# Modulated transformer block: causal attention and routed mixture-of-experts feed-forward

A Trainium2 kernel in raw Bass, and a series of changes to it. Each change is traced through the code, then its result is given.

The kernel runs one transformer block over `B` = 8 sequences of 512 tokens: a modulated layer norm, 16-head causal attention in `G` = 4 groups of four heads, and a routed feed-forward. `walk` gives every engine the tasks of a `PROLOGUE` and then of iterations 0 to 8, in an order that `slots` makes for that engine, so that the attention of one sequence overlaps the feed-forward of the previous one. In attention, `s1` puts scores into two alternating `s1_bank` banks, `dve` reduces them to `row_max`, and the maxima return as three BF16 rows of `q_stack` against rows of minus one in `k_stack`. The `s2` matmul then yields scores minus the row maximum, which `act` exponentiates into `probs`. All ordering between engines comes from explicit semaphores whose targets are mostly computed from the iteration, group and unit.

## The inputs

The reference program's inputs, by name, type and shape:

~~~text
L0_attn_x: float32 [8, 512, 128]
L0_attn_Wq: float32 [128, 128]
L0_attn_bq: float32 [128]
L0_attn_Wk: float32 [128, 128]
L0_attn_bk: float32 [128]
L0_attn_Wv: float32 [128, 128]
L0_attn_bv: float32 [128]
L0_attn_Wo: float32 [128, 128]
L0_attn_bo: float32 [128]
L0_attn_gamma: float32 [128]
L0_attn_beta: float32 [128]
L0_ffn_router: float32 [128, 8]
L0_ffn_experts_gate: float32 [8, 128, 64]
L0_ffn_experts_up: float32 [8, 128, 64]
L0_ffn_experts_down: float32 [8, 64, 128]
L0_ffn_shared_gate: float32 [128, 128]
L0_ffn_shared_up: float32 [128, 128]
L0_ffn_shared_down: float32 [128, 128]
L0_c: float32 [8, 128]
L0_wmod: float32 [128, 768]
~~~

## The kernel

This version passes the check below. Parts that the changes do not touch are left out, as marked.

~~~python
from contextlib import ExitStack
import numpy as np
import concourse.bass as bass
from concourse import mybir
F32 = mybir.dt.float32
BF16 = mybir.dt.bfloat16
ALU = mybir.AluOpType
ACT = mybir.ActivationFunctionType
AX_X = mybir.AxisListType.X
P = 128
B = 8
T = 512
TT = T // P
C = 128
H = 16
DH = C // H
GH = 4
G = H // GH
PARTS = 3
KROWS = PARTS * PARTS * DH
MROWS = KROWS + PARTS
SROWS = PARTS * DH
E = 8
DE = 64
FB = E * DE // P
MB = FB + 1
VC = 32
EPS = 1e-5
SCALE = DH ** -0.5
NEXT_UP = 1.1 * 2.0 ** -24
MASKED = -3.0e38
S1_UNITS = ([(h, 1, 3) for h in range(GH)] + [(h, 1, 2) for h in range(GH)]
            + [(0, 2, 1), (2, 2, 1)] + [(0, 4, 0)])
S2_UNITS = ([[(h, 0)] for h in range(GH)] + [[(h, 3), (h, 1)] for h in range(GH)]
            + [[(0, 2), (1, 2)], [(2, 2), (3, 2)]])
U1, U2 = len(S1_UNITS), len(S2_UNITS)
P_AT = {0: 0, 3: 512, 1: 640, 2: 1024}
P_LEN = 1280
PV_ORDER = [(0, 1), (1, 2), (3, 2), (2, 3)]
SELECT_AFTER = (3, 7, 9)
SELECTS = len(SELECT_AFTER)
EXTRA = {
    0: {0: [("xin", "next"), ("xs", "next")], 2: [("mod0", "first"), ("uev", "")], 3: [("xn", "next")],
        4: [("xres", "prev")], 6: [("o", "")], 8: [("wdb", "prev")], 10: [("msplit", "cur"), ("xt", "next")],
        13: [("max", "cur")]},
    1: {0: [("q", "next")], 2: [("uev", "")], 3: [("mod1", "first"), ("k", "next")],
        5: [("o", "")], 7: [("stack", "next"), ("ot", "prev")],
        8: [("y", "prev"), ("ystat", "prev"), ("mod2", "first")], 9: [("yn", "prev"), ("mod3", "first")],
        10: [("msplit", "cur")], 11: [("x2", "prev"), ("mod4", "first"), ("centre0", "first")], 12: [("max", "cur")],
        13: [("x2stat", "prev")], 14: [("v", "next")]},
    2: {0: [("x2n", "prev"), ("centre1", "first")], 2: [("uev", ""), ("x2t", "prev")],
        5: [("g0", "prev"), ("lg", "prev"), ("route", "prev"), ("prob", "prev")],
# ... lines 53 to 61 left out
LAST = ["y", "ystat", "yn", "x2", "x2stat", "x2n", "x2t", "lg", "route", "prob", "above", "rank",
        "g0", "u0", "g1", "g2", "u1", "g3", "ct", "u2", "c0", "g4", "c1", "u3", "u4", "c2", "c3",
        "down0", "down1", "down2", "down3", "down4", "fin"]
PV_STEPS = [13, 1, 2, 2]
STEPS = 15
S1_STEPS = [0, 0, 2, 2, 3, 5, 5, 7, 8, 9, 10]
S2_STEPS = [4, 6, 6, 8, 8, 9, 10, 10, 12, 13]
LATER = {
# ... lines 70 to 78 left out
def numbered(name):
    return (name[:-1], int(name[-1])) if name[-1].isdigit() and name != "x2" else (name, 0)
# ... lines 81 to 85 left out
    def put(s, k, rank, name, a):
        at = STEPS * s + k + later.get((s, name, a), 0)
        out.append((min(at, STEPS * G - 1), rank, len(out), (s, name, a)))
# ... lines 89 to 111 left out
PROLOGUE = [(0, *numbered(name)) for name in (
    "xin", "xs", "cond", "xn", "late", "xt", "gates0", "q", "gates1", "k", "gates2", "stack", "v", "gates3")]
KINDS = {-1: PROLOGUE, 0: slots(False, True, True), **{b: slots(True, True, True) for b in range(1, B - 1)},
         B - 1: slots(True, True, False), B: slots(True, False, False)}
LOOP = (1, B - 1)
MISC_TASKS = ("o", "ot", "y", "x2t", "lg", "ct", "c", "xt", "q", "k", "v", "max")
def misc_uses(kind):
    return [x for x in KINDS[kind] if x[1] in MISC_TASKS]
def s_of(it, task):
    return next(s for s, name, _ in KINDS[it if isinstance(it, int) else 1] if name == task)
def misc_at(it, task):
    before = len(misc_uses(-1))
    if isinstance(it, int) and it <= 0:
        return (before if it == 0 else 0) + misc_uses(it).index(task)
    before += len(misc_uses(0))
    each = len(misc_uses(1))
    if isinstance(it, int) and it >= LOOP[1]:
        before += (LOOP[1] - 1) * each + (len(misc_uses(B - 1)) if it == B else 0)
        return before + misc_uses(it).index(task)
    return it * each + (before - each + misc_uses(1).index(task))
def v_use(b):
    return misc_at(b - 1, (s_of(b - 1, "v"), "v", 0))
def need(eng, sem, value):
    if not isinstance(value, int) or value > 0:
        eng.wait_ge(sem, value)
def need_all(eng, const, *waits):
    waits = [(m, v if isinstance(v, int) else eng.to_reg(v)) for m, v in waits]
    eng.wait_ge(*const)
    for m, v in waits:
        need(eng, m, v)
def walk(eng, engine, run):
    for task in PROLOGUE:
        run(-1, *task)
    for task in slots(False, True, True, engine):
        run(0, *task)
    for it in range(*LOOP):
        for task in slots(True, True, True, engine):
            run(it, *task)
    for task in slots(True, True, False, engine):
        run(B - 1, *task)
    for task in slots(True, False, False, engine):
        run(B, *task)
def block_kernel(nc, x, Wq, bq, Wk, bk, Wv, bv, Wo, bo, gamma, beta, router, w_gate, w_up, w_down,
                 sh_gate, sh_up, sh_down, cond, wmod, out):
    q_scr = nc.dram_tensor("q_scr", [P, PARTS, T], BF16, kind="Internal").ap()
    k_scr = [nc.dram_tensor(f"k_scr{r}", [P, PARTS, T], BF16, kind="Internal").ap()
             for r in range(PARTS)]
    with ExitStack() as ctx:
        def sb(name, shape, dt=F32):
            return ctx.enter_context(nc.sbuf_tensor(name, shape, dt))
        def bank(name):
            return ctx.enter_context(nc.psum_tensor(name, [P, 512], F32))
        def sem(name):
            return ctx.enter_context(nc.semaphore(name))
# ... lines 166 to 172 left out
        wd = sb("wd", [P, MB, C])
        w_router = sb("w_router", [P, P])
        bq_col, bk_col = sb("bq_col", [P, 1]), sb("bk_col", [P, 1])
        bv_col, bv_rep = sb("bv_col", [P, 1]), sb("bv_rep", [P, P])
        wo_sum, wo_mean, bo_sum, bo_mean = (sb(x, [P, 1]) for x in ("wo_sum", "wo_mean", "bo_sum", "bo_mean"))
        bo_row, gamma_row, beta_row = (sb(x, [P, C]) for x in ("bo_row", "gamma_row", "beta_row"))
        wmod_sb = sb("wmod_sb", [P, 6 * C])
        cond_sb, cond_t, cond_s = (sb(x, [B, P]) for x in ("cond_sb", "cond_t", "cond_s"))
        cond_T = sb("cond_T", [P, B])
        cond_rep = sb("cond_rep", [P, B, P])
        mod_cols = sb("mod_cols", [P, 4, B])
        gate_a, gate_b = sb("gate_a", [P, B, C]), sb("gate_b", [P, B, C])
        gate_sign, gate_abs = sb("gate_sign", [P, B, C]), sb("gate_abs", [P, B, C])
        gamma_a, beta_a = sb("gamma_a", [P, B, C]), sb("beta_a", [P, B, C])
        ident, ident_bf = sb("ident", [P, P]), sb("ident_bf", [P, P], BF16)
        causal = sb("causal", [P, P], BF16)
        pick = sb("pick", [P, FB, 2, DE], BF16)
        neg_half = sb("neg_half", [P, TT])
        zero_row = sb("zero_row", [1, 512], BF16)
        x_in, x_n = sb("x_in", [P, TT, C]), sb("x_n", [P, TT, C])
        h1T = sb("h1T", [P, T])
        q_parts, k_parts = sb("q_parts", [P, PARTS, T], BF16), sb("k_parts", [P, PARTS, T], BF16)
        q_rest, k_rest = sb("q_rest", [P, T]), sb("k_rest", [P, T])
        q_stack, k_stack = sb("q_stack", [P, H, T], BF16), sb("k_stack", [P, H, T], BF16)
        v_aug = [sb(f"v_aug{i}", [P, TT, H, VC]) for i in range(2)]
        row_max = [sb(f"row_max{i}", [P, PARTS, GH, TT]) for i in range(2)]
        max_rows = sb("max_rows", [PARTS * GH * TT, P], BF16)
        probs = [sb(f"probs{i}", [P, GH, P_LEN]) for i in range(2)]
        u_sb = sb("u_sb", [P, T])
        denom = sb("denom", [P, TT * GH])
        o_tok = sb("o_tok", [P, TT, C])
        oT = sb("oT", [P, T])
        x_res, y_sb, x2, x2_n = (sb(x, [P, TT, C]) for x in ("x_res", "y_sb", "x2", "x2_n"))
        h2T = sb("h2T", [P, T])
        stats = {k: sb(f"stats_{k}", [P, TT, 6]) for k in ("x", "x2")}
        mean_var = {k: sb(f"mean_var_{k}", [P, TT, 2]) for k in ("x", "x2")}
        var_eps = {k: sb(f"var_eps_{k}", [P, TT]) for k in ("x", "y", "x2")}
        rstd = {k: sb(f"rstd_{k}", [P, TT]) for k in ("x", "y", "x2")}
        y_sq, square = sb("y_sq", [P, TT]), sb("square", [P, TT, C])
        wd_b = sb("wd_b", [P, MB, C])
        lmax, esum, erec = (sb(x, [P, TT]) for x in ("lmax", "esum", "erec"))
        logit, expo, rank, coef, coef_rest = (
            sb(x, [P, TT, E]) for x in ("logit", "expo", "rank", "coef", "coef_rest"))
        prob = sb("prob", [P, TT, 2 * E])
        above = sb("above", [P, TT, E, E])
        coef_parts = sb("coef_parts", [P, TT, P], BF16)
        coef_T = sb("coef_T", [P, T], BF16)
        tanh_sb, silu_sb = sb("tanh_sb", [P, T]), sb("silu_sb", [P, T])
        hidden = sb("hidden", [P, MB, T])
        coef_sb = sb("coef_sb", [P, T])
        out_sb = sb("out_sb", [P, TT, C])
        qkv_in = sem("qkv_in")
        rows_in = sem("rows_in")
        ffn_in = sem("ffn_in")
# ... lines 227 to 250 left out
            sem(x) for x in ("x2_stats", "x2_mv", "x2_ve", "x2_rstd", "x2_norm"))
        y_scaled, x2_ready = sem("y_scaled"), sem("x2_ready")
        lmax_ready, expo_ready = sem("lmax_ready"), sem("expo_ready")
        route_step, coef_ready, coef_step, coef_split = (
            sem(x) for x in ("route_step", "coef_ready", "coef_step", "coef_split"))
        weighted = sem("weighted")
        gate_written, tanh_ready, gate_read = sem("gate_written"), sem("tanh_ready"), sem("gate_read")
        up_written, up_read = sem("up_written"), sem("up_read")
        down_written, stored = sem("down_written"), sem("stored")
        block = ctx.enter_context(nc.Block())
        QKV_DMAS, ROW_DMAS, FFN_DMAS = 5, 4, 11
        Q_DMAS = 2 * PARTS
        SCR_DMAS = 1 + 1 + 2 * (PARTS - 1)
        GATE_USES = MB + 1
        ROUTE_STEPS = 6
        def tok(dram, b):
            return dram[b].rearrange("(t p) c -> p t c", p=P)
        def upper(ap):
            return ap.bitcast(BF16)[..., 1::2]
        def over_tiles(row):
            return row.unsqueeze(1).to_broadcast([P, TT, C])
        def first(it):
            return isinstance(it, int) and it == -1
        def last(it):
            return isinstance(it, int) and it == B
        def gate_of(it, a):
            return s1_bank[0] if last(it) and a % 2 else gate_bank
        def up_of(it, a):
            return s1_bank[1] if last(it) and a % 2 else up_bank
        def silu_of(it, a):
            return coef_sb if last(it) and a % 2 else silu_sb
        def down_of(it):
            return s2_bank[0] if last(it) else gate_bank
        @block.sync
        def _(sp):
# ... lines 286 to 288 left out
            for dst, src in ((wq, Wq), (wk, Wk), (wv, Wv)):
                sp.dma_start(dst[:, :], src).then_inc(qkv_in, 16)
            sp.dma_start(bq_col[:, :], bq.unsqueeze(1)).then_inc(qkv_in, 16)
            sp.dma_start(bk_col[:, :], bk.unsqueeze(1)).then_inc(qkv_in, 16)
            def load_stacks(it, g, written=scr_written):
                need(sp, s2_written, it * (G * U2) + U2 * (g + 1 - G))
                need(sp, written, it * (16 * SCR_DMAS) + 16 * SCR_DMAS)
                heads = slice(GH * g, GH * g + GH)
                for r in range(PARTS):
                    rows = slice(SROWS * r, SROWS * (r + 1))
                    for stack, scr in ((q_stack, q_scr), (k_stack, k_scr[r])):
                        src = scr.rearrange("(h d) s t -> (d s) h t", d=DH)
                        sp.dma_start(stack[rows, heads, :], src[:, heads, :]).then_inc(stacked[g], 16)
            def run(it, s, name, a):
# ... lines 303 to 305 left out
                if name == "stack":
# ... lines 307 to 309 left out
                    for rows, done in (((slice(0, P // G), first_written), (slice(P // G, P), scr_written))
# ... lines 311 to 315 left out
                        for r in range(1, PARTS):
                            sp.dma_start(k_scr[r][rows, 0:PARTS - r, :], k_parts[rows, r:PARTS, :]).then_inc(done, 16)
                            sp.dma_start(k_scr[r][rows, PARTS - r:PARTS, :], k_parts[rows, 0:r, :]).then_inc(done, 16)
                        if done is first_written:
                            sp.wait_ge(minus_ones, 1)
# ... lines 321 to 327 left out
                if name == "max":
                    sp.wait_ge(misc_read, misc_at(it, (s, "max", 0)) + 1)
                    sp.dma_start(q_stack[KROWS:MROWS, GH * s:GH * s + GH, :].rearrange("p h (b t) -> p (h b) t", t=P),
                                 max_rows[:, :]).then_inc(max_landed, 16)
                if name == "fin":
                    sp.wait_ge(gate_read, it * GATE_USES)
                    sp.dma_start(tok(out, it - 1), out_sb[:, :, :]).then_inc(stored, 16)
            def has_next(it):
                return not isinstance(it, int) or it < B - 1
            walk(sp, "sp", run)
            sp.wait_ge(stored, 16 * B)
        @block.gpsimd
        def _(pool):
            nc.gpsimd.memset(ident[:, :], 0.0)
            nc.gpsimd.memset(neg_half[:, :], -0.5)
            nc.gpsimd.memset(zero_row[:, :], 0.0)
            nc.gpsimd.memset(ident_bf[:, :], 0.0)
            nc.gpsimd.memset(w_router[:, :], 0.0)
            nc.gpsimd.memset(causal[:, :], 0.0).then_inc(const_step, 1)
            pool.wait_ge(const_step, 1)
            for m in (ident, ident_bf):
                final = nc.gpsimd.affine_select(out=m[:, :], in_=m[:, :], compare_op=ALU.not_equal, fill=1.0,
                                               base=0, pattern=[[-1, P]], channel_multiplier=1)
            final = nc.gpsimd.affine_select(out=causal[:, :], in_=causal[:, :], compare_op=ALU.is_ge, fill=MASKED,
                                           base=0, pattern=[[-1, P]], channel_multiplier=1)
            final.then_inc(const_done, 1)
            def late_constants():
                nc.gpsimd.memset(pick[:, :, :, :], 0.0)
                nc.gpsimd.memset(coef_parts[:, :, :], 0.0)
                for va in v_aug:
                    final = nc.gpsimd.memset(va[:, :, :, :], 0.0)
                final.then_inc(const_step, 1)
                pool.wait_ge(const_step, 2)
                for va in v_aug:
                    final = nc.gpsimd.memset(va[:, :, :, DH:DH + 1], 1.0)
                final.then_inc(const_step, 1)
                for part in range(PARTS):
                    pool.wait_ge(const_step, 3 + part)
                    nc.gpsimd.affine_select(out=pick[:, :, :, :], in_=pick[:, :, :, :], compare_op=ALU.not_equal,
                                            fill=1.0, base=-part * E, pattern=[[-2, FB], [-1, 2], [0, DE]],
                                            channel_multiplier=1).then_inc(const_step, 1)
                pool.wait_ge(const_step, 3 + PARTS)
            def inv_std(key, mv_sem, ve_sem, rstd_sem, b1):
                need_all(pool, (const_done, 1), (mv_sem, b1))
                nc.gpsimd.tensor_scalar(var_eps[key][:, :], mean_var[key][:, :, 1], EPS, None, ALU.add).then_inc(ve_sem, 1)
                pool.wait_ge(ve_sem, b1)
                nc.gpsimd.tensor_tensor(rstd[key][:, :], var_eps[key][:, :], neg_half[:, :], ALU.pow).then_inc(rstd_sem, 1)
            def split_rest(it, name, parts, rest, second, done):
                need_all(pool, (const_done, 1), (misc_read, misc_at(it, name) + 1), (scr_written, it * (16 * SCR_DMAS) + 16 * SCR_DMAS))
                nc.gpsimd.tensor_scalar(parts[:, 1, :], rest[:, :], 1.0, None, ALU.mult).then_inc(second, 1)
                pool.wait_ge(second, it + 2)
                nc.gpsimd.tensor_tensor(parts[:, 2, :], rest[:, :], parts[:, 1, :], ALU.subtract).then_inc(done, 1)
            def run(it, s, name, a):
                if name == "xs":
# ... lines 382 to 398 left out
                if name == "c" and not last(it):
                    pool.wait_ge(misc_read, misc_at(it, (s, "c", a)) + 1)
                    pool.wait_ge(up_read, it * MB + (a + 1 - MB))
                    nc.gpsimd.tensor_tensor(hidden[:, a, :], hidden[:, a, :], coef_sb[:, :], ALU.mult).then_inc(weighted, 1)
                if name == "q" and not first(it):
                    split_rest(it, (s, "q", 0), q_parts, q_rest, q_second, q_split)
# ... lines 405 to 442 left out
        def _(act):
# ... lines 444 to 451 left out
            for dst, experts, shared in ((wg, w_gate, sh_gate), (wu, w_up, sh_up)):
                act.dma_start(dst[:, 0:FB * P].rearrange("p (e d) -> p e d", e=E),
                              experts.rearrange("e h d -> h e d")).then_inc(ffn_in, 16)
                act.dma_start(dst[:, FB * P:MB * P], shared).then_inc(ffn_in, 16)
            for m in range(FB):
                act.dma_start(wd[:, m, :], w_down[2 * m:2 * m + 2].rearrange("e d h -> (e d) h")).then_inc(ffn_in, 16)
# ... lines 458 to 460 left out
            def part_first(it, name, col, parts, first):
                act.wait_ge(misc_written, misc_at(it, name) + 1)
                need(act, scr_written, it * (16 * SCR_DMAS) + 16 * SCR_DMAS)
                nc.scalar.activation(parts[:, 0, :], misc[:, :], ACT.Identity, bias=col[:, 0:1]).then_inc(first, 1)
            def run(it, s, name, a):
# ... lines 466 to 468 left out
                if name == "xt":
                    act.wait_ge(misc_written, misc_at(it, (s, "xt", 0)) + 1)
                    nc.scalar.activation(h1T[:, :], misc[:, :], ACT.Identity, scale=mod_cols[:, 1, it + 1].unsqueeze(1),
                                         bias=mod_cols[:, 0, it + 1].unsqueeze(1)).then_inc(misc_read, 1)
                if name == "q":
                    part_first(it, (s, "q", 0), bq_col, q_parts, q_first)
                if name == "k":
                    part_first(it, (s, "k", 0), bk_col, k_parts, k_first)
                if name == "v":
                    act.wait_ge(misc_written, misc_at(it, (s, "v", 0)) + 1)
                    need(act, pv_done, it * G)
                    if first(it):
                        act.wait_ge(const_step, 3)
                    nc.scalar.activation(v_aug[(it + 1) % 2][:, :, :, 0:DH],
                                         misc[:, :].rearrange("p (t h d) -> p t h d", t=TT, h=H),
                                         ACT.Copy).then_inc(misc_read, 1)
                if name == "s2":
# ... lines 486 to 493 left out
                    else:
                        dst = pr[:, h:h + 2, P_AT[2]:P_AT[2] + 256]
                        src = src.rearrange("p (a b) -> p a b", a=2)
                    nc.scalar.activation(dst, src, ACT.Exp, scale=SCALE).then_inc(exp_done, 1)
                if name == "uev":
                    act.wait_ge(pv_done, it * G + (s - 1))
# ... lines 500 to 505 left out
                if name == "max":
                    k = misc_at(it, (s, "max", 0)) + 1
                    act.wait_ge(misc_written, k)
                    need(act, max_landed, it * (16 * G) + 16 * s)
                    nc.scalar.activation(max_rows[:, :], misc_bf[0:PARTS * GH * TT, 0:P], ACT.Copy).then_inc(misc_read, 1)
                if name == "ot":
                    act.wait_ge(misc_written, misc_at(it, (s, "ot", 0)) + 1)
                    nc.scalar.activation(oT[:, :], misc[:, :], ACT.Copy).then_inc(misc_read, 1)
                if name == "x2t":
                    act.wait_ge(misc_written, misc_at(it, (s, "x2t", 0)) + 1)
                    nc.scalar.activation(h2T[:, :], misc[:, :], ACT.Identity, scale=mod_cols[:, 3, it - 1].unsqueeze(1),
                                         bias=mod_cols[:, 2, it - 1].unsqueeze(1)).then_inc(misc_read, 1)
                if name == "ystat":
                    act.wait_ge(misc_read, misc_at(it, (s_of(it, "y"), "y", 0)) + 1)
                    for t in range(TT):
                        final = nc.scalar.activation(square[:, t, :], y_sb[:, t, :], ACT.Square, accum_out=y_sq[:, t:t + 1])
                    final.then_inc(y_squares, 1)
                if name == "route":
                    act.wait_ge(misc_read, misc_at(it, (s_of(it, "lg"), "lg", 0)) + 1)
                    nc.scalar.activation(expo[:, :, :], logit[:, :, :], ACT.Exp).then_inc(expo_ready, 1)
                if name == "ct":
                    act.wait_ge(misc_written, misc_at(it, (s, "ct", 0)) + 1)
                    nc.scalar.activation(coef_T[:, :], misc_bf[:, 0:T], ACT.Copy).then_inc(misc_read, 1)
                if name == "c" and not last(it):
                    act.wait_ge(misc_written, misc_at(it, (s, "c", a)) + 1)
                    need(act, weighted, it * FB + (a - FB))
                    nc.scalar.activation(coef_sb[:, :], misc[:, :], ACT.Copy).then_inc(misc_read, 1)
                if name == "g":
                    act.wait_ge(gate_written, it * MB + (a + 1 - MB))
                    if a > 0:
                        act.wait_ge(gate_read, it * GATE_USES + (a - GATE_USES))
                    nc.scalar.activation(tanh_sb[:, :], gate_of(it, a)[:, :], ACT.Tanh, scale=0.5).then_inc(tanh_ready, 1)
            walk(act, "act", run)
        @block.vector
        def _(dve):
            nc.vector.memset(k_stack[64:MROWS, :, :].rearrange("p h t -> p (h t)").bitcast(F32),
                             float(np.array([0xBF80BF80], np.uint32).view(np.float32)[0])).then_inc(minus_ones, 1)
            def condition():
                dve.wait_ge(ct_step, 1)
                nc.vector.scalar_tensor_tensor(cond_s[:, :], cond_t[:, :], 1.0, cond_sb[:, :], ALU.add,
                                               ALU.mult).then_inc(ct_step, 1)
                dve.wait_ge(cond_mm, 1)
                nc.vector.tensor_scalar(cond_T[:, :], pv_bank[:, 0:B], 0.5, None, ALU.mult).then_inc(ct_step, 1)
                dve.wait_ge(cond_mm, 2)
                nc.vector.tensor_copy(mod_cols[:, 0::2, :], up_bank[:, 0:2 * B].rearrange("p (j b) -> p j b", j=2)).then_inc(ct_step, 1)
                nc.vector.tensor_scalar(mod_cols[:, 1::2, :], up_bank[:, 2 * B:4 * B].rearrange("p (j b) -> p j b", j=2),
                                        1.0, None, ALU.add).then_inc(ct_step, 1)
                dve.wait_ge(ct_step, 5)
                nc.vector.tensor_copy(cond_rep[:, :, :], cond_T[:, :].unsqueeze(2).to_broadcast([P, B, P])).then_inc(ct_step, 1)
            def gates(i):
                dve.wait_ge(cond_mm, 3 + i)
                gate, banks = ((gate_a, s1_bank), (gate_b, s2_bank))[i // 2]
                half = B // 2
                nc.vector.tensor_copy(gate[:, half * (i % 2):half * (i % 2 + 1), :],
                                      banks[i % 2][:, 0:half * C].rearrange("p (b c) -> p b c", b=half)).then_inc(gates_read, 1)
            def modulation(i):
# ... lines 562 to 566 left out
                if i in (0, 2):
                    nc.vector.tensor_scalar(gate_sign[:, :, :], gate[:, :, :], 0.0, 2.0, ALU.is_ge, ALU.mult).then_inc(ct_step, 1)
                    dve.wait_ge(ct_step, at + 1)
                    nc.vector.tensor_scalar(gate_sign[:, :, :], gate_sign[:, :, :], -1.0, None, ALU.add).then_inc(ct_step, 1)
                if i in (1, 3):
                    nc.vector.tensor_tensor(gate_abs[:, :, :], gate[:, :, :], gate_sign[:, :, :], ALU.mult).then_inc(ct_step, 1)
# ... lines 573 to 575 left out
                if i == 4:
# ... lines 577 to 580 left out
                    nc.vector.tensor_tensor(beta_a[:, :, :], gate_a[:, :, :],
                                            beta_row[:, :].unsqueeze(1).to_broadcast([P, B, C]), ALU.mult).then_inc(vec_setup, 1)
                    dve.wait_ge(vec_setup, 1)
            def centre(i):
                if i == 0:
                    dve.wait_ge(ffn_in, 16 * FFN_DMAS)
                    nc.vector.reduce_sum(wo_sum[:, :], wo[:, :], AX_X).then_inc(centred, 1)
                    nc.vector.reduce_sum(bo_sum[:, :], bo_row[:, :], AX_X).then_inc(centred, 1)
                    nc.vector.tensor_copy(bv_rep[:, :], bv_col[:, 0:1].to_broadcast([P, P]))
                    dve.wait_ge(centred, 2)
# ... lines 591 to 595 left out
                if i == 1:
                    dve.wait_ge(bias_mm, 1)
                    nc.vector.tensor_tensor(bo_row[:, :], gate_bank[:, 0:C], bo_row[:, :], ALU.add).then_inc(centred, 1)
            def layer_stats(key, src, st_sem, mv_sem, b1):
                for t in range(TT):
                    final = nc.vector.bn_stats(stats[key][:, t, :], src[:, t, :])
                final.then_inc(st_sem, 1)
                need_all(dve, (const_done, 1), (st_sem, b1))
                for t in range(TT):
                    final = nc.vector.bn_aggr(mean_var[key][:, t, :], stats[key][:, t, :])
                final.then_inc(mv_sem, 1)
            def normalise(key, dst, src, rstd_sem, norm_sem, b1):
                dve.wait_ge(rstd_sem, b1)
                for t in range(TT):
                    final = nc.vector.tensor_scalar(dst[:, t, :], src[:, t, :], mean_var[key][:, t, 0:1],
                                                   rstd[key][:, t:t + 1], ALU.subtract, ALU.mult)
                final.then_inc(norm_sem, 1)
# ... lines 613 to 625 left out
            def run(it, s, name, a):
# ... lines 627 to 635 left out
                if name == "centre":
                    centre(a)
                if name == "xn" and first(it):
                    normalise("x", x_n, x_in, x_rstd, x_norm, 1)
                if name == "q":
                    rest_of(it, name, bq_col, q_parts, q_rest, q_first, q_split)
                if name == "k":
                    rest_of(it, name, bk_col, k_parts, k_rest, k_first, k_split)
                if name == "s1":
                    u = U1 * s + a
                    h, nh, qt = S1_UNITS[a]
                    dve.wait_ge(s1_written, it * (G * U1) + (u + 1))
                    if a == 0:
                        need(dve, max_landed, it * (16 * G) + 16 * (s - 1))
                    w = P * (qt + 1)
                    nc.vector.reduce_max(row_max[s % 2][:, 0, h:h + nh, qt],
                                         s1_bank[u % 2][:, 0:nh * w].rearrange("p (h k) -> p h k", h=nh),
                                         AX_X).then_inc(s1_reduced, 1)
                if name == "msplit":
                    z = row_max[s % 2][:, :, :, :].rearrange("p k h t -> p k (h t)")
                    n2 = it * (G * 2) + 2 * s
                    dve.wait_ge(s1_reduced, it * (G * U1) + U1 * (s + 1))
                    nc.vector.tensor_tensor(z[:, 1, :], z[:, 0, :], upper(z[:, 0, :]), ALU.subtract).then_inc(max_step, 1)
                    dve.wait_ge(max_step, n2 + 1)
                    nc.vector.tensor_tensor(z[:, 2, :], z[:, 1, :], upper(z[:, 1, :]), ALU.subtract).then_inc(max_step, 1)
                if name == "o":
                    g = (s - 2) % G
                    dve.wait_ge(misc_written, misc_at(it, (s, "o", 0)) + 1)
                    if g == 0 and not (isinstance(it, int) and it == 0):
                        dve.wait_ge(misc_written, misc_at(it, (s_of(it, "ot"), "ot", 0)) + 1)
                    view = misc[:, :].rearrange("p (c v) -> p c v", v=VC)
                    nc.vector.reciprocal(denom[:, :].unsqueeze(2), view[:, :, DH:DH + 1]).then_inc(denom_ready, 1)
                    dve.wait_ge(denom_ready, it * G + (s - 1))
                    nc.vector.tensor_tensor(
# ... lines 670 to 673 left out
                if name == "y":
                    k = misc_at(it, (s, "y", 0)) + 1
                    dve.wait_ge(misc_written, k)
                    if it == 1:
                        dve.wait_ge(centred, 7)
                    nc.vector.tensor_tensor(y_sb[:, :, :], misc_tok, over_tiles(bo_row[:, :]), ALU.add).then_inc(misc_read, 1)
                if name == "yn":
                    dve.wait_ge(y_rstd, it)
# ... lines 682 to 685 left out
                if name == "x2":
                    dve.wait_ge(y_scaled, it)
                    dve.wait_ge(xres_ready, it)
                    nc.vector.tensor_tensor(x2[:, :, :], y_sb[:, :, :], x_res[:, :, :], ALU.add).then_inc(x2_ready, 1)
                if name == "x2stat":
                    dve.wait_ge(x2_ready, it)
# ... lines 692 to 694 left out
                if name == "route":
                    dve.wait_ge(misc_written, misc_at(it, (s_of(it, "lg"), "lg", 0)) + 1)
                    lg = misc_tok[:, :, 0:E]
                    nc.vector.reduce_max(lmax[:, :], lg, AX_X).then_inc(lmax_ready, 1)
                    dve.wait_ge(lmax_ready, it)
                    nc.vector.tensor_tensor(logit[:, :, :], lg, lmax[:, :].unsqueeze(2).to_broadcast([P, TT, E]),
                                            ALU.subtract).then_inc(misc_read, 1)
                if name == "prob":
                    r0 = it * ROUTE_STEPS - ROUTE_STEPS
                    dve.wait_ge(expo_ready, it)
                    nc.vector.reduce_sum(esum[:, :], expo[:, :, :], AX_X).then_inc(route_step, 1)
                    dve.wait_ge(route_step, r0 + 1)
                    nc.vector.reciprocal(erec[:, :], esum[:, :]).then_inc(route_step, 1)
# ... lines 708 to 711 left out
                    nc.vector.scalar_tensor_tensor(prob[:, :, E:2 * E], prob[:, :, 0:E], NEXT_UP, prob[:, :, 0:E],
                                                   ALU.mult, ALU.add).then_inc(route_step, 1)
                if name == "above":
                    r0 = it * ROUTE_STEPS - ROUTE_STEPS
# ... lines 716 to 740 left out
                if name == "fin":
                    need(dve, stored, it * 16 - 16)
                    dve.wait_ge(down_written, it)
                    nc.vector.tensor_tensor(out_sb[:, :, :], down_of(it)[:, :].rearrange("p (t c) -> p t c", t=TT),
                                            x2[:, :, :], ALU.add).then_inc(gate_read, 1)
            walk(dve, "dve", run)
        @block.tensor
        def _(pe):
            def condition():
                pe.wait_ge(const_done, 1)
                pe.wait_ge(ct_step, 2)
                nc.tensor.transpose(pv_bank[:, 0:B], cond_s[:, :], ident[0:B, 0:B]).then_inc(cond_mm, 1)
                pe.wait_ge(ct_step, 3)
                for i, j in enumerate((0, 3, 1, 4)):
                    final = nc.tensor.matmul(up_bank[:, B * i:B * (i + 1)], wmod_sb[:, C * j:C * (j + 1)], cond_T[:, :],
                                            start=True, stop=True)
                final.then_inc(cond_mm, 1)
            def gates(i):
                pe.wait_ge(ct_step, 6)
                half = B // 2
                for b in range(half):
                    last_mm = nc.tensor.matmul((s1_bank, s2_bank)[i // 2][i % 2][:, C * b:C * (b + 1)],
                                               cond_rep[:, half * (i % 2) + b, :],
                                               wmod_sb[:, C * (2, 5)[i // 2]:C * ((2, 5)[i // 2] + 1)],
                                               start=True, stop=True)
                last_mm.then_inc(cond_mm, 1)
            def take_misc(it, task):
                need(pe, misc_read, misc_at(it, task))
            def transposes(dst, src, idn):
                for t in range(TT):
                    final = nc.tensor.transpose(dst[:, P * t:P * (t + 1)], src(t), idn[:, :])
                return final
            def run(it, s, name, a):
# ... lines 774 to 777 left out
                if name == "centre" and a == 1:
                    pe.wait_ge(centred, 6)
                    nc.tensor.matmul(gate_bank[:, 0:C], bv_rep[:, :], wo[:, :], start=True, stop=True).then_inc(bias_mm, 1)
                if name == "v" and isinstance(it, int) and it == 0:
                    pe.wait_ge(ffn_in, 16 * FFN_DMAS)
                    pe.wait_ge(const_step, 3 + PARTS)
                if name == "q" and isinstance(it, int):
                    pe.wait_ge(qkv_in, 16 * QKV_DMAS)
# ... lines 786 to 789 left out
                if name in ("q", "k"):
                    take_misc(it, (s, name, 0))
                    nc.tensor.matmul(misc[:, :], (wq if name == "q" else wk)[:, :], h1T[:, :],
                                     start=True, stop=True).then_inc(misc_written, 1)
                if name == "v":
                    take_misc(it, (s, "v", 0))
                    for t in range(TT):
                        final = nc.tensor.matmul(misc_tok[:, t, :], h1T[:, P * t:P * (t + 1)], wv[:, :],
                                                start=True, stop=True)
                    final.then_inc(misc_written, 1)
                if name == "s1":
                    u = U1 * s + a
                    h0, nh, qt = S1_UNITS[a]
                    if a == 0:
                        if isinstance(it, int) and it == 0 and s == 0:
                            pe.wait_ge(gates_read, 4)
                        pe.wait_ge(stacked[s], it * (16 * Q_DMAS) + 16 * Q_DMAS)
                    need(pe, s1_reduced, it * (G * U1) + (u - 1))
                    w = P * (qt + 1)
                    dst = s1_bank[u % 2]
                    for i in range(nh):
                        h = GH * s + h0 + i
                        nc.tensor.matmul(dst[:, w * i:w * (i + 1)], q_stack[0:KROWS, h, P * qt:P * (qt + 1)],
                                         k_stack[0:KROWS, h, 0:w], start=True, stop=False)
                        final = nc.tensor.matmul(dst[:, w * (i + 1) - P:w * (i + 1)], ident_bf[:, :], causal[:, :],
                                                start=False, stop=True)
                    final.then_inc(s1_written, 1)
                if name == "s2":
                    u = U2 * (s - 1) + a
                    g = (s - 1) % G
                    if a == 0:
                        pe.wait_ge(max_landed, it * (16 * G) + 16 * s)
                    need(pe, exp_done, it * (G * U2) + (u - 1))
                    dst, at = s2_bank[u % 2], 0
                    for h, j in S2_UNITS[a]:
                        w = T - P * j
                        hh = GH * g + h
                        final = nc.tensor.matmul(dst[:, at:at + w], k_stack[0:MROWS, hh, P * j:P * (j + 1)],
                                                q_stack[0:MROWS, hh, P * j:T], start=True, stop=True)
                        at += w
                    final.then_inc(s2_written, 1)
# ... lines 831 to 844 left out
                if name == "max":
                    need_all(pe, (const_done, 1), (max_step, it * (G * 2) + 2 * (s + 1)), (misc_read, misc_at(it, (s, "max", 0))))
                    nc.tensor.transpose(misc_bf[0:PARTS * GH * TT, 0:P],
                                        upper(row_max[s % 2][:, :, :, :].rearrange("p k h t -> p (k h t)")),
                                        ident_bf[:, :]).then_inc(misc_written, 1)
                if name == "o":
                    pe.wait_ge(u_ready, it * G + (s - 1))
# ... lines 852 to 874 left out
                if name == "ct":
                    pe.wait_ge(coef_split, it)
                    take_misc(it, (s, "ct", 0))
                    transposes(misc_bf, lambda t: coef_parts[:, t, :], ident_bf).then_inc(misc_written, 1)
                if name == "g":
                    if a == 0:
# ... lines 881 to 923 left out
_INS = ["L0_attn_x", "L0_attn_Wq", "L0_attn_bq", "L0_attn_Wk", "L0_attn_bk", "L0_attn_Wv", "L0_attn_bv",
# ... lines 925 to 927 left out
def kernel(**inputs):
# ... lines 929 to 933 left out
    for name in _INS:
        a = np.ascontiguousarray(inputs[name])
        arrays[f"in_{name}"] = a
        args.append(nc.dram_tensor(f"in_{name}", a.shape, mybir.dt.from_np(a.dtype), kind="ExternalInput").ap())
    args.append(nc.dram_tensor("out_x", (B, T, C), F32, kind="ExternalOutput").ap())
# ... lines 939 to 942 left out
~~~

## The check

Each version is built for the chip and then run in the instruction-level simulator with its race detector on. The run must end, and the outputs must be finite and agree with the reference within bounds. A version can fail by a data race (a PSUM bank conflict among them), a semaphore race, a deadlock, NaN or inf, wrong values, a read of memory that it has not written, or a refusal by the build. The simulator fills memory that was never written with NaN and refuses most reads of bytes that still belong to an earlier tile.

## Change 1, to the kernel above

~~~diff
--- before.py
+++ after.py
@@ -185,7 +185,7 @@
         gate_sign, gate_abs = sb("gate_sign", [P, B, C]), sb("gate_abs", [P, B, C])
         gamma_a, beta_a = sb("gamma_a", [P, B, C]), sb("beta_a", [P, B, C])
         ident, ident_bf = sb("ident", [P, P]), sb("ident_bf", [P, P], BF16)
-        causal = sb("causal", [P, P], BF16)
+        causal_row, masked = sb("causal_row", [P, T]), sb("masked", [P, T])
         pick = sb("pick", [P, FB, 2, DE], BF16)
         neg_half = sb("neg_half", [P, TT])
         zero_row = sb("zero_row", [1, 512], BF16)
@@ -343,12 +343,12 @@
             nc.gpsimd.memset(zero_row[:, :], 0.0)
             nc.gpsimd.memset(ident_bf[:, :], 0.0)
             nc.gpsimd.memset(w_router[:, :], 0.0)
-            nc.gpsimd.memset(causal[:, :], 0.0).then_inc(const_step, 1)
+            nc.gpsimd.memset(causal_row[:, :], 0.0).then_inc(const_step, 1)
             pool.wait_ge(const_step, 1)
             for m in (ident, ident_bf):
                 final = nc.gpsimd.affine_select(out=m[:, :], in_=m[:, :], compare_op=ALU.not_equal, fill=1.0,
                                                base=0, pattern=[[-1, P]], channel_multiplier=1)
-            final = nc.gpsimd.affine_select(out=causal[:, :], in_=causal[:, :], compare_op=ALU.is_ge, fill=MASKED,
+            final = nc.gpsimd.affine_select(out=causal_row[:, T - P:T], in_=causal_row[:, T - P:T], compare_op=ALU.is_ge, fill=MASKED,
                                            base=0, pattern=[[-1, P]], channel_multiplier=1)
             final.then_inc(const_done, 1)
             def late_constants():
@@ -809,10 +809,8 @@
                     dst = s1_bank[u % 2]
                     for i in range(nh):
                         h = GH * s + h0 + i
-                        nc.tensor.matmul(dst[:, w * i:w * (i + 1)], q_stack[0:KROWS, h, P * qt:P * (qt + 1)],
-                                         k_stack[0:KROWS, h, 0:w], start=True, stop=False)
-                        final = nc.tensor.matmul(dst[:, w * (i + 1) - P:w * (i + 1)], ident_bf[:, :], causal[:, :],
-                                                start=False, stop=True)
+                        final = nc.tensor.matmul(dst[:, w * i:w * (i + 1)], q_stack[0:KROWS, h, P * qt:P * (qt + 1)],
+                                                k_stack[0:KROWS, h, 0:w], start=True, stop=True)
                     final.then_inc(s1_written, 1)
                 if name == "s2":
                     u = U2 * (s - 1) + a
~~~

The change drops the `causal` matmul from each `s1` unit, so `reduce_max` reads unmasked scores, and replaces `causal` with a `causal_row` that `pool` fills and a `masked` that nothing uses. Two things are to be checked: whether a `row_max` taken over future keys too is still a shift that leaves every softmax row finite with a nonzero denominator, and whether no reader of `causal` remains.

For a unit `(h, nh, qt)` the matmul and `reduce_max` both cover w = 128 · (qt + 1) key columns. `s2` pairs key tile j with queries `P * j:T`, so every score it forms has its key inside that range. After the rows of minus one in `k_stack` subtract the maximum, no exponent is above zero by more than rounding, and every `ACT.Exp` is finite.

The shift is common to a row and cancels through the `reciprocal` written to `denom`. A denominator vanishes only where a future key of the diagonal tile beats every allowed key by at least about 87 after `SCALE` = 0.354, a raw gap near 246. Raw scores are eight-term products of projected, layer-normalised tokens; with features of order one they are of order ten. `s2` itself never carried the mask, so the masking of `probs` is untouched.

Four printed lines name `causal`: its declaration, memset, select and `s1` matmul. Three now name `causal_row` and the fourth is deleted. `const_step` and `const_done` still get one increment each there, and `s1_written` one per unit.

Verdict: it passes the check.

Result: the version passed the check.

## Change 2, on top of change 1

~~~diff
--- before.py
+++ after.py
@@ -185,7 +185,7 @@
         gate_sign, gate_abs = sb("gate_sign", [P, B, C]), sb("gate_abs", [P, B, C])
         gamma_a, beta_a = sb("gamma_a", [P, B, C]), sb("beta_a", [P, B, C])
         ident, ident_bf = sb("ident", [P, P]), sb("ident_bf", [P, P], BF16)
-        causal_row, masked = sb("causal_row", [P, T]), sb("masked", [P, T])
+        causal_row = sb("causal_row", [P, T])
         pick = sb("pick", [P, FB, 2, DE], BF16)
         neg_half = sb("neg_half", [P, TT])
         zero_row = sb("zero_row", [1, 512], BF16)
@@ -648,9 +648,12 @@
                     if a == 0:
                         need(dve, max_landed, it * (16 * G) + 16 * (s - 1))
                     w = P * (qt + 1)
-                    nc.vector.reduce_max(row_max[s % 2][:, 0, h:h + nh, qt],
-                                         s1_bank[u % 2][:, 0:nh * w].rearrange("p (h k) -> p h k", h=nh),
-                                         AX_X).then_inc(s1_reduced, 1)
+                    for i in range(nh):
+                        final = nc.vector.tensor_tensor_reduce(
+                            out=s1_bank[u % 2][:, w * i:w * (i + 1)], in0=s1_bank[u % 2][:, w * i:w * (i + 1)],
+                            in1=causal_row[:, T - w:T], scale=1.0, scalar=MASKED, op0=ALU.add, op1=ALU.max,
+                            accum_out=row_max[s % 2][:, 0, h + i, qt].unsqueeze(1))
+                    final.then_inc(s1_reduced, 1)
                 if name == "msplit":
                     z = row_max[s % 2][:, :, :, :].rearrange("p k h t -> p k (h t)")
                     n2 = it * (G * 2) + 2 * s
~~~

The change replaces the `reduce_max` of each `s1` unit with one `tensor_tensor_reduce` per head, which adds `causal_row`, writes the sum back into `s1_bank` and puts the maximum in `row_max`; `masked` goes. Two things are to be checked: whether the in-place writes to `s1_bank` are ordered against the matmuls by `s1_written` and `s1_reduced`, and whether `causal_row` is complete before `dve` first reads it.

PE writes unit u into `s1_bank[u % 2]` once `s1_reduced` counts u - 1, so unit u - 2, that bank's previous user, has been reduced. `dve` starts unit u once `s1_written` counts u + 1. The increment sits on `final`, the last of nh instructions in a queue that the Trainium skill's PSUM page calls strict FIFO. Head i owns columns `w * i:w * (i + 1)` and its own `row_max` element, so neighbouring instructions overlap nowhere. The same page permits one PSUM input and a 4-byte PSUM output. The next matmul has `start=True` and overwrites the sums.

`causal_row` is zero in columns 0 to 383 and holds the mask in 384 to 511, so `T - w:T` puts the mask on the unit's last 128 keys. Its select increments `const_done`, for which PE's `condition` waits before its first `cond_mm` increment. The first `s1` matmul waits for `gates_read` at 4, and the fourth `gates` for `cond_mm` at 6, which is all of 2 + 4. `dve` reads `causal_row` only behind that matmul's `s1_written`.

Verdict: it passes the check.

Result: the version passed the check.

## Change 3, on top of change 2

~~~diff
--- before.py
+++ after.py
@@ -185,7 +185,7 @@
         gate_sign, gate_abs = sb("gate_sign", [P, B, C]), sb("gate_abs", [P, B, C])
         gamma_a, beta_a = sb("gamma_a", [P, B, C]), sb("beta_a", [P, B, C])
         ident, ident_bf = sb("ident", [P, P]), sb("ident_bf", [P, P], BF16)
-        causal_row = sb("causal_row", [P, T])
+        causal_row, masked = sb("causal_row", [P, T]), sb("masked", [P, T])
         pick = sb("pick", [P, FB, 2, DE], BF16)
         neg_half = sb("neg_half", [P, TT])
         zero_row = sb("zero_row", [1, 512], BF16)
@@ -650,7 +650,7 @@
                     w = P * (qt + 1)
                     for i in range(nh):
                         final = nc.vector.tensor_tensor_reduce(
-                            out=s1_bank[u % 2][:, w * i:w * (i + 1)], in0=s1_bank[u % 2][:, w * i:w * (i + 1)],
+                            out=masked[:, w * i:w * (i + 1)], in0=s1_bank[u % 2][:, w * i:w * (i + 1)],
                             in1=causal_row[:, T - w:T], scale=1.0, scalar=MASKED, op0=ALU.add, op1=ALU.max,
                             accum_out=row_max[s % 2][:, 0, h + i, qt].unsqueeze(1))
                     final.then_inc(s1_reduced, 1)
~~~

The change declares `masked` again and sends the elementwise output of `tensor_tensor_reduce` there instead of back into `s1_bank`. Two things are to be checked: whether the writes of consecutive `s1` units to the same columns of `masked` are ordered as the race detector requires, and whether nothing needs the masked scores in `s1_bank` once `row_max` is written.

`S1_UNITS` begins with `(0, 1, 3)` and `(1, 1, 3)`. Both have nh = 1 and w = 512, so units 0 and 1 each write `masked[:, 0:512]`. On `dve`, unit 0 waits for `s1_written` at 1 and unit 1 for `s1_written` at 2. The second count comes from PE's unit 1, whose own gate is `s1_reduced` at u - 1 = 0, and `need` issues no wait for 0. That matmul fills `s1_bank[1]` and can finish while unit 0 is still being reduced. No semaphore value that unit 1 observes therefore includes the completion of unit 0, and the two writes of `masked` are unordered. Later units of a group get no more from PE's gate, which covers reductions through u - 2, never u - 1.

`s1_bank` holds nothing needed later. `msplit` takes `row_max`, and the bank's next `s1` matmul has `start=True`.

The Trainium skill's VectorE page says the drain between operations is no data-visibility fence, so queue order supplies no missing wait. `masked` is only ever written, so a chip would not be harmed; the detector's rule is what breaks, at the second unit.

Verdict: it fails with a data race.

Result: the version failed with a data race.

~~~text
RaceCondition: Single-core race (core 0)
WRITE(masked) without proper synchronization with prior op WRITE(masked) which is DVE instruction #29, but this WRITE is only synchronized with DVE instructions through #28.
Prior Instruction I-2617 : DVE TENSOR_TENSOR_REDUCE_ADD_MAX wait:S[s1_written]>=1 out=[dt.float32@masked_set:[[512, 128], [1, 512]], dt.float32@row_max0_set+3:[[48, 128], [1, 1]]] in=[dt.float32@s1_bank0_set:[[512, 128], [1, 512]], dt.float32@causal_row_set:[[512, 128], [1, 512]], -300000000000000000000000000000000000000, 1] isa_opcode=174 verify=True op_name=TENSOR_TENSOR_REDUCE_ADD_MAX rd1_en=True subdim=0 shape=CustomDveShape.TTSS imm2=0.0 row=1 perf_max=0 stateful=False 
[cut]
~~~

## Change 4, to the kernel above

~~~diff
--- before.py
+++ after.py
@@ -208,7 +208,7 @@
         mean_var = {k: sb(f"mean_var_{k}", [P, TT, 2]) for k in ("x", "x2")}
         var_eps = {k: sb(f"var_eps_{k}", [P, TT]) for k in ("x", "y", "x2")}
         rstd = {k: sb(f"rstd_{k}", [P, TT]) for k in ("x", "y", "x2")}
-        y_sq, square = sb("y_sq", [P, TT]), sb("square", [P, TT, C])
+        y_sq, square = sb("y_sq", [P, TT]), sb("square", [P, C])
         wd_b = sb("wd_b", [P, MB, C])
         lmax, esum, erec = (sb(x, [P, TT]) for x in ("lmax", "esum", "erec"))
         logit, expo, rank, coef, coef_rest = (
@@ -518,7 +518,7 @@
                 if name == "ystat":
                     act.wait_ge(misc_read, misc_at(it, (s_of(it, "y"), "y", 0)) + 1)
                     for t in range(TT):
-                        final = nc.scalar.activation(square[:, t, :], y_sb[:, t, :], ACT.Square, accum_out=y_sq[:, t:t + 1])
+                        final = nc.scalar.activation(square[:, :], y_sb[:, t, :], ACT.Square, accum_out=y_sq[:, t:t + 1])
                     final.then_inc(y_squares, 1)
                 if name == "route":
                     act.wait_ge(misc_read, misc_at(it, (s_of(it, "lg"), "lg", 0)) + 1)
~~~

The change shrinks `square` from `[P, TT, C]` to `[P, C]`, so all `TT` `ACT.Square` activations of `ystat` write their elementwise output to the same columns. Two things are to be checked: whether those back-to-back writes to `square` on one engine are allowed without a wait between them, and whether no instruction reads `square`, with `y_sq` alone carrying the result.

`ystat` issues `TT` = 4 `ACT.Square` activations in a row. Before the loop `act` waits on `misc_read`, which `dve` increments when `y_sb` is written; that orders the input. Inside the loop there is no wait, and the only increment, `y_squares`, hangs on the last activation. With `square` as `[P, TT, C]` the index t gave each activation 128 columns of its own. As `[P, C]`, all four write `square[:, :]`, the same 128 columns.

The activation at t = 1 thus overwrites what t = 0 wrote, with no semaphore showing that t = 0 has completed. Sharing a queue does not supply this: the Trainium skill's ScalarE page measures back-to-back ACTIVATEs overlapping by about 93 ns. This is an unordered pair of writes to `square`, first met at t = 1 of the first `ystat`.

The sums leave by `accum_out=y_sq[:, t:t + 1]`, four separate columns that do not depend on what remains in `square`. On a chip `y_sq` would be unharmed; it is the race detector's rule that the second activation breaks.

Verdict: it fails with a data race.

Result: the version failed with a data race.

~~~text
RaceCondition: Single-core race (core 0)
WRITE(square) without proper synchronization with prior op WRITE(square) which is Activation instruction #85, but this WRITE is only synchronized with Activation instructions through #82.
Prior Instruction I-1487 : ACT Activation wait:S[misc_read]>=22 out=[dt.float32@square_set:[[128, 128], [1, 128]], dt.float32@y_sq_set:[[4, 128], [1, 1]]] in=[dt.float32@y_sb_set:[[512, 128], [1, 128]], 0, 1, 0] func=ActivationFunctionType.Square 
Current Instruction I-1488 : ACT Activation out=[dt.float32@square_set:[[128, 128], [1, 128]], dt.float32@y_sq_set+1:[[4, 128], [1, 1]]] in=[dt.float32@y_sb_set+128:[[512, 128], [1, 128]], 0, 1, 0] func=ActivationFunctionType.Square 
~~~
